# A change to a kernel

A Trainium2 kernel in raw Bass. Each change is traced through the code before it is run; then its result is given, and at the end why.

## The inputs

From the reference program:

~~~python
kernel_name = 'mk_flamingo_gated_d2_seqx_r8_b98d10'
~~~

The reference program's inputs, by name, type and shape:

~~~text
x: float32 [32, 128, 128]
ctx_1024: float32 [32, 128, 128]
g_xattn: float32 [2]
g_ffn: float32 [2]
L0_xattn_Wq: float32 [128, 128]
L0_xattn_bq: float32 [128]
L0_xattn_Wk: float32 [128, 128]
L0_xattn_bk: float32 [128]
L0_xattn_Wv: float32 [128, 128]
L0_xattn_bv: float32 [128]
L0_xattn_Wo: float32 [128, 128]
L0_xattn_bo: float32 [128]
L0_ffn_ln_scale: float32 [128]
L0_ffn_ln_bias: float32 [128]
L0_ffn_attn_w: float32 [128, 128]
L0_ffn_attn_b: float32 [128]
L0_ffn_gate_w: float32 [8, 128]
L0_ffn_w1: float32 [8, 128, 512]
L0_ffn_b1: float32 [8, 512]
L0_ffn_w2: float32 [8, 512, 128]
L0_ffn_b2: float32 [8, 128]
L0_ffn_next_w: float32 [128, 128]
L0_ffn_next_b: float32 [128]
L1_xattn_Wq: float32 [128, 1024]
L1_xattn_Wk: float32 [128, 1024]
L1_xattn_Wv: float32 [128, 1024]
L1_xattn_Wo: float32 [1024, 128]
L1_xattn_bo: float32 [128]
L1_ffn_router_w: float32 [8, 128]
L1_ffn_gate_w: float32 [8, 352, 128]
L1_ffn_up_w: float32 [8, 352, 128]
L1_ffn_down_w: float32 [8, 128, 352]
~~~

## The kernel

This version passes the check below. Parts that the changes do not touch are left out, as marked.

~~~python
from contextlib import ExitStack
import numpy as np
import concourse.bass as bass
from concourse import mybir
ALU = mybir.AluOpType
ACT = mybir.ActivationFunctionType
F32 = mybir.dt.float32
F16 = mybir.dt.float16
BF16 = mybir.dt.bfloat16
I32 = mybir.dt.int32
AX = mybir.AxisListType
P = 128
B = 32
PAIRS = B // 2
# ... lines 15 to 18 left out
E = 8
H0 = 4
# ... lines 21 to 36 left out
    last = None
    for n, (lhsT, rhs) in enumerate(pairs):
        last = nc.tensor.matmul(out, lhsT, rhs, start=start and n == 0, stop=stop and n == len(pairs) - 1,
                                skip_group_check=True)
# ... lines 41 to 43 left out
def prepare(nc, ctx, normed, raw, A, k):
    def sb(name, shape, dt=F32):
        return ctx.enter_context(nc.sbuf_tensor(name, shape, dt))
# ... lines 47 to 50 left out
    k.ident = sb("ident", [P, P])
# ... lines 52 to 62 left out
    k.next_wT = sb("next_wT", [P, P])
    k.ffn_cols = sb("ffn_cols", [P, 4])
    k.b1 = sb("b1", [P, E, H0])
    k.b2 = sb("b2", [P, E])
    k.w1 = sb("w1", [P, E, H0 * P])
    k.w2 = sb("w2", [P, E, H0, P])
# ... lines 69 to 92 left out
    k.norms = Norms(nc, normed, k)
    k.pick_strip = k.norms.shared[:, 1, 1].rearrange("p u n -> p (u n)").bitcast(BF16).rearrange("p (j n) -> p j n", j=4)
# ... lines 95 to 97 left out
    k.norms.xn = k.w_raw[:, 0:8 * P].rearrange("p (w s u n) -> p w s u n", w=2, s=2, u=2)
# ... lines 99 to 107 left out
    with ExitStack() as tmp:
        def tb(name, shape, dt=F32):
            return tmp.enter_context(nc.sbuf_tensor(name, shape, dt))
        def sem(name):
            return tmp.enter_context(nc.semaphore(name))
# ... lines 113 to 118 left out
        with nc.Block() as block:
# ... lines 120 to 127 left out
            def _(pool):
                nc.gpsimd.memset(k.ident[:, :], 0.0).then_inc(const_ready, 1)
                nc.gpsimd.iota(numbers[:, :], pattern=[[P, B]], base=0, channel_multiplier=1).then_inc(numbered, 1)
                pool.wait_ge(const_ready, 1)
                nc.gpsimd.affine_select(out=k.ident[:, :], in_=k.ident[:, :], compare_op=ALU.not_equal, fill=1.0,
# ... lines 133 to 151 left out
            def _(dve):
                nc.vector.memset(k.stack_sel[:, :, :, :, :], 0.0).then_inc(zeroed, 1)
                dve.wait_ge(const_ready, 2)
                nc.vector.tensor_reduce(picks[:, :], k.ident[:, :].rearrange("p (r g) -> p g r", g=G)[:, 0:4, :], AX.X, ALU.add).then_inc(selected, 1)
                dve.wait_ge(zeroed, 1)
                for n, copies in enumerate((slice(0, 4, 2), slice(1, 4, 2), slice(0, 2), slice(2, 4))):
                    nc.vector.tensor_copy(k.stack_sel[:, n, :, copies, :],
                                          k.ident[:, :].rearrange("p (h a d) -> p h a d", h=H, a=1).broadcast_to([P, H, 2, D0])).then_inc(selected, 1)
# ... lines 160 to 187 left out
def load_weights(nc, sp, A, k, batches_done):
# ... lines 189 to 195 left out
    for t, name in ((k.attn_wT, "L0_ffn_attn_w"), (k.next_wT, "L0_ffn_next_w")):
        sp.dma_start(t[:, :], A[name]).then_inc(k.ffn0_landed, 16)
        ffn0 += 16
    for n, name in enumerate(("L0_ffn_ln_scale", "L0_ffn_ln_bias", "L0_ffn_attn_b", "L0_ffn_next_b")):
        sp.dma_start(k.ffn_cols[:, n:n + 1], column(A[name])).then_inc(k.ffn0_landed, 16)
# ... lines 201 to 203 left out
    sp.dma_start(k.w2[:, :, :, :].rearrange("p e c n -> p (e c) n"),
                 A["L0_ffn_w2"].rearrange("e (c p) n -> p (e c) n", p=P)).then_inc(k.ffn0_landed, 16)
    sp.dma_start(k.b1[:, :, :].rearrange("p e c -> p (e c)"), A["L0_ffn_b1"]).then_inc(k.ffn0_landed, 16)
    sp.dma_start(k.b2[:, :], A["L0_ffn_b2"]).then_inc(k.ffn0_landed, 16)
# ... lines 208 to 214 left out
def load_rows(nc, sp, k, i, landed, before=None):
# ... lines 216 to 223 left out
class Norms:
    def __init__(self, nc, ctx, k):
        def sb(name, shape):
            return ctx.enter_context(nc.sbuf_tensor("n_" + name, shape, F32))
        def sem(name):
            return ctx.enter_context(nc.semaphore("n_" + name))
# ... lines 230 to 245 left out
    def statistics(self, dve, g, w, wait=True):
# ... lines 247 to 257 left out
    def deviations(self, pool, g, w, wait=True):
        pool.wait_ge(self.var_ready, 2 * g + 2)
        if wait:
            pool.wait_ge(self.ready, 4 * (g - 1))
        self.nc.gpsimd.tensor_tensor(self.rstd[:, w, :, :], self.var[:, w, :, :], self.half[:, :, :], ALU.pow).then_inc(self.rstd_ready, 1)
# ... lines 263 to 275 left out
def first_attention(nc, A, k):
# ... lines 277 to 280 left out
    with ExitStack() as ctx:
        def sb(name, shape, dt=F32):
            return ctx.enter_context(nc.sbuf_tensor("l0_" + name, shape, dt))
        def sem(name):
            return ctx.enter_context(nc.semaphore("l0_" + name))
# ... lines 286 to 290 left out
        xn = k.norms.shared[:, 0]
# ... lines 292 to 298 left out
        neg_max = k.norms.shared[:, 1, 0]
# ... lines 300 to 304 left out
        heads_out, headsT = (k.norms.shared[:, 0, w, 1, :] for w in range(2))
# ... lines 306 to 308 left out
        names = ("primed bn_done stats_ready norm_step xn_ready cT_hi_ready cT_ready bias_added T_moved T_hi_ready T_lo_ready qk_done qk_hi_ready "
                 "qk_lo_ready v_done V_ready q_stacked k_stacked stack_q stack_k scored max_ready maxT_moved maxT_ready shifted "
                 "exp_done pv_done sums_ready sums_moved inv_ready heads_ready heads_moved headsT_ready projected x_done tokens_landed w_hi_ready").split()
        late_zeroed, tg_ready, wo_scaled, centred, router_moved, router_ready = map(sem, "late_zeroed tg_ready wo_scaled centred router_moved router_ready".split())
        (primed, bn_done, stats_ready, norm_step, xn_ready, cT_hi_ready, cT_ready, bias_added, T_moved, T_hi_ready, T_lo_ready, qk_done, qk_hi_ready,
         qk_lo_ready, v_done, V_ready, q_stacked, k_stacked, stack_q, stack_k, scored, max_ready, maxT_moved, maxT_ready, shifted,
         exp_done, pv_done, sums_ready, sums_moved, inv_ready, heads_ready, heads_moved, headsT_ready, projected, x_done, tokens_landed, w_hi_ready) = map(sem, names)
        def row(t, n):
            return t[:, bass.ds(n, 1), 0:P].rearrange("p a n -> p (a n)")
        def every_step(engine, step):
            for n in range(FIRST, DEEP * LOOP[0]):
                step(n, n, lambda ahead, n=n: 0 <= n + ahead < B)
            with engine.Fori(*LOOP) as i:
# ... lines 322 to 334 left out
        with nc.Block() as block:
            @block.sync
            def _(sp):
# ... lines 338 to 342 left out
                k.ffn0_total = load_weights(nc, sp, A, k, x_done)
# ... lines 344 to 347 left out
            def _(dve):
# ... lines 349 to 405 left out
                def add_to_x(n):
                    dve.wait_ge(projected, n + 1)
                    dve.wait_ge(bias_added, n + 1)
                    nc.vector.tensor_tensor(row(k.x_sb, n), projected_bank(n)[:, 2 * P:3 * P], row(k.x_sb, n), ALU.add).then_inc(x_done, 1)
                def step(n, s, live):
# ... lines 411 to 428 left out
                    if live(-3):
                        add_to_x(n - 3)
# ... lines 431 to 448 left out
                    if isinstance(n, int):
                        if n == FIRST + 1:
                            prime()
                        if n == 0:
                            k.norms.prime()
                        if n in (B - 4, B - 3):
                            dve.wait_ge(k.norms.primed, 2)
                            k.norms.statistics(dve, n - B + 4, n - B + 4, wait=False)
                        if n in (B - 2, B - 1):
                            k.norms.normalised(dve, n - B + 2, n - B + 2)
                        if n in (B - 1, B):
                            k.norms.statistics(dve, n - B + 3, (n - B + 3) % 2)
# ... lines 461 to 464 left out
            def _(pool):
# ... lines 466 to 490 left out
                with pool.Fori(SPLIT_FROM // DEEP, SPLIT_TO // DEEP) as i:
# ... lines 492 to 500 left out
                pool.wait_ge(k.norms.primed, 2)
                for g in range(4):
                    k.norms.deviations(pool, g, g % 2, wait=g > 1)
            @block.scalar
            def _(act):
# ... lines 506 to 513 left out
                def projected_hi(n, s):
                    act.wait_ge(qk_done, n + 1)
                    for m in range(2):
                        nc.scalar.activation(qk_hi[:, s % 2, m, :], front_bank[:, (2 + m) * P:(3 + m) * P], ACT.Identity,
                                             bias=k.bias0[:, m:m + 1]).then_inc(qk_hi_ready, 1)
# ... lines 519 to 548 left out
                for n in range(4):
                    act.wait_ge(k.folded, n // 2 + 1)
                    nc.scalar.activation(k.M_hi[:, there(n), :], k.fold_bank[n][:, :].rearrange("p (h n) -> p h n", h=4), ACT.Identity, scale=k.tg[:, 1:2])\
                        .then_inc(k.M_hi_ready, 1)
            @block.tensor
            def _(pe):
                def transpose(n, s):
                    pe.wait_ge(xn_ready, n + 1)
                    if s >= 1:
                        pe.wait_ge(qk_lo_ready, 2 * n)
                    if s >= 4:
                        pe.wait_ge(V_ready, n - 3)
                    nc.tensor.transpose(front_bank[:, 0:P], xn[:, s % 2, 0, :], k.ident[:, :]).then_inc(T_moved, 1)
# ... lines 562 to 578 left out
                def stack_up(n, s, m, done):
# ... lines 580 to 583 left out
                    if m == 0 and s >= 5:
                        pe.wait_ge(x_done, n - 4)
# ... lines 586 to 600 left out
                def transpose_maxima(n, s, beside):
                    if not beside:
                        pe.wait_ge(max_ready, R * n + R)
                    nc.tensor.transpose(misc_bank[:, 0:P], neg_max[:, s % 2, :], k.ident[:, :]).then_inc(maxT_moved, 1)
# ... lines 605 to 628 left out
                def transpose_sums(n):
                    pe.wait_ge(sums_ready, n + 1)
                    for j in range(4):
                        last = nc.tensor.transpose(sum_bank[:, j * P:j * P + P], sums[:, j * P:j * P + P], k.ident[:, :])
                    last.then_inc(sums_moved, 1)
                def transpose_heads(n, s, beside):
                    pe.wait_ge(heads_ready, n + 1)
                    if not beside and s >= 1:
                        pe.wait_ge(x_done, n)
                    nc.tensor.transpose(misc_bank[:, P:2 * P], heads_out[:, :], k.ident[:, :]).then_inc(heads_moved, 1)
# ... lines 639 to 648 left out
                def step(n, s, live):
# ... lines 650 to 658 left out
                    if live(0):
                        transpose_maxima(n, s, live(1))
                    if live(-2):
                        transpose_sums(n - 2)
                    if isinstance(n, int) and n == B:
                        pe.wait_ge(k.late_landed, 16 * 2)
                        fold(0)
                    if isinstance(n, int) and n == B + 1:
                        fold(1)
                    if live(0):
                        project_values(n, s, live(3))
                    if live(2):
                        stack_up(n + 2, s + 2, 0, q_stacked)
                    if live(3):
                        project(n + 3, live(0))
                    if live(1):
                        score_by_query(n + 1, s + 1, 1)
                    if live(0):
                        score_by_key(n, s, 0)
                    if live(2):
                        stack_up(n + 2, s + 2, 1, k_stacked)
                    if live(-2):
                        transpose_heads(n - 2, s - 2, live(0))
                    if live(-1):
                        weigh(n - 1, s - 1, live(0))
                    if live(4):
                        transpose(n + 4, s + 4)
                    if isinstance(n, int) and n == -1:
                        pe.wait_ge(centred, 3)
                        nc.tensor.transpose(misc_bank[:, 0:E], k.router_c[:, :], k.ident[0:E, 0:E]).then_inc(router_moved, 1)
                for n in range(WARM_UP):
                    nc.tensor.matmul(sum_bank[:, :], k.pick_strip[:, 0, :], k.pick_strip[:, :, :].rearrange("p j n -> p (j n)"),
                                     start=True, stop=True)
                every_step(pe, step)
def first_ffn(nc, A, k, norms):
    with ExitStack() as ctx:
        def sb(name, shape, dt=F32):
            return ctx.enter_context(nc.sbuf_tensor("f0_" + name, shape, dt))
        def sem(name):
            return ctx.enter_context(nc.semaphore("f0_" + name))
        unit = sb("unit", [P, 3])
        znT = sb("znT", [P, 2, 2, 2 * P])
        xaT = sb("xaT", [P, 2 * P])
        hid = sb("hid", [P, H0, 2 * P])
        eoT = sb("eoT", [P, 2 * P])
        outT = sb("outT", [P, 2 * P])
        t_bank, attn_bank, eo_bank, next_bank = (ctx.enter_context(nc.psum_tensor(f"f0_bank{n}", [P, 512], F32)) for n in range(4))
        hid_bank = k.fold_bank
        names = ("primed T_moved T_ready attn_done xa_ready "
                 "hid_done hid_ready eo_done eo_ready next_done outT_ready back_done x_done").split()
        (primed, T_moved, T_ready, attn_done, xa_ready,
         hid_done, hid_ready, eo_done, eo_ready, next_done, outT_ready, back_done, x_done) = map(sem, names)
        with nc.Block() as block:
            @block.sync
            def _(sp):
                for c, (c0, rows) in enumerate(CHUNKS):
                    sp.dma_start(k.downT[0:rows, c, :, :].rearrange("p e n -> p (e n)"), A["L1_ffn_down_w"][c0:c0 + rows, :]).then_inc(k.down_landed, 16)
            @block.vector
            def _(dve):
                nc.vector.memset(unit[:, 0:1], 0.0).then_inc(primed, 1)
                nc.vector.memset(unit[:, 2:3], 0.0).then_inc(x_done, 2)
                dve.wait_ge(k.ffn0_landed, k.ffn0_total)
                def transposed(g, w):
                    dve.wait_ge(T_moved, g + 1)
                    nc.vector.tensor_copy(znT[:, w, 0, :], t_bank[:, 0:2 * P]).then_inc(T_ready, 1)
                    nc.vector.tensor_scalar(znT[:, w, 1, :], t_bank[:, 2 * P:4 * P], k.ffn_cols[:, 0:1], k.ffn_cols[:, 1:2],
                                            ALU.mult, ALU.add).then_inc(T_ready, 1)
                def attended(g, w):
                    dve.wait_ge(T_ready, 2 * g + 1)
                    dve.wait_ge(attn_done, g + 1)
                    nc.vector.scalar_tensor_tensor(out=xaT[:, :], in0=attn_bank[:, 0:2 * P], scalar=k.ffn_cols[:, 2:3],
                                                   in1=znT[:, w, 0, :], op0=ALU.add, op1=ALU.add).then_inc(xa_ready, 1)
                def add_to_x(g):
                    dve.wait_ge(back_done, g + 1)
                    for u in range(2):
                        nc.vector.scalar_tensor_tensor(out=norms.x(2 * g + u), in0=attn_bank[:, (2 + u) * P:(3 + u) * P], scalar=k.tg[:, 2:3],
                                                       in1=norms.x(2 * g + u), op0=ALU.mult, op1=ALU.add).then_inc(x_done, 1)
                k.folded_lo(dve, 2)
                transposed(0, 0)
                k.folded_lo(dve, 3)
# ... lines 739 to 757 stand in the diff
                nc.scalar.activation(unit[:, 1:2], unit[:, 0:1], ACT.Gelu)
                act.wait_ge(k.ffn0_landed, k.ffn0_total)
                def hidden(g, e):
                    for c in range(H0):
                        act.wait_ge(hid_done, H0 * g + c + 1)
# ... lines 763 to 776 stand in the diff
                def transpose(g, w):
                    pe.wait_ge(norms.ready, 4 * g + 4)
                    for s in range(2):
                        for u in range(2):
                            last = nc.tensor.transpose(t_bank[:, (2 * s + u) * P:(2 * s + u + 1) * P], norms.xn[:, w, s, u, :], k.ident[:, :])
                    last.then_inc(T_moved, 1)
                def attend(g, w, back=True):
                    pe.wait_ge(T_ready, 2 * g + 2)
                    if back:
                        pe.wait_ge(x_done, 2 * g)
                    nc.tensor.matmul(attn_bank[:, 0:2 * P], k.attn_wT[:, :], znT[:, w, 1, :], start=True, stop=True).then_inc(attn_done, 1)
                def first_product(g, e):
                    pe.wait_ge(xa_ready, g + 1)
                    for c in range(H0):
                        nc.tensor.matmul(hid_bank[c][:, 0:2 * P], k.w1[:, e, c * P:c * P + P], xaT[:, :],
                                         start=True, stop=True).then_inc(hid_done, 1)
                keep_awake(nc, k, eo_bank, 3)
                transpose(0, 0)
                keep_awake(nc, k, eo_bank, 4)
                attend(0, 0, back=False)
# ... lines 797 to 818 stand in the diff
        def sb(name, shape, dt=F32):
            return ctx.enter_context(nc.sbuf_tensor("l1_" + name, shape, dt))
        def sem(name):
            return ctx.enter_context(nc.semaphore("l1_" + name))
        carrier = sb("carrier", [P, 3])
        taker = sb("taker", [P, 8])
        bn = sb("bn", [P, 2, 6])
        stats = sb("stats", [P, 2, 2])
        work = sb("work", [P, 2, 4])
        xn = sb("xn", [P, 2, P])
        bias_row = sb("bias_row", [P, P])
        T_hi = sb("T_hi", [P, P], F16)
        T_lo = sb("T_lo", [P, P], F16)
        qk_hi = sb("qk_hi", [P, 2, 2, H // 2, P], F16)
        qk_lo = sb("qk_lo", [P, 2, 2, H // 2, P], F16)
        qk = k.w1[:, 0:4, :].rearrange("p (u m) n -> p u m n", u=2)
        Z = sb("Z", [P, 2, H, P + 1])
        neg_max = sb("neg_max", [P, P])
        neg_maxT = sb("neg_maxT", [P, P], BF16)
        probs = sb("probs", [P, H, P])
        inv = sb("inv", [P, H])
        acc = sb("acc", [P, 2, ROW])
        rows = sb("rows", [P, 2, ROW])
        rowsT = sb("rowsT", [P, 2, P])
        row_bn = sb("row_bn", [P, 2, 6])
        row_stats = sb("row_stats", [P, 2, 2])
        row_var = sb("row_var", [P, 2])
        row_mean = sb("row_mean", [P, 2])
        row_half = sb("row_half", [P, 2])
        logits = sb("logits", [P, 2, E])
        best = sb("best", [P, 2])
        equal = sb("equal", [P, 2, E])
        less8 = sb("less8", [P, E])
        first = sb("first", [P, 2])
        onehot = sb("onehot", [P, 2, E], BF16)
        before = sb("before", [P, P], BF16)
        ones = sb("ones", [P, P], BF16)
        ranks = sb("ranks", [P, 3, E])
        place = sb("place", [P, 2, E])
        slot = sb("slot", [P, 2])
        slot_i = sb("slot_i", [P, 2], mybir.dt.uint32)
        region = sb("region", [P, E])
        ends = sb("ends", [P, E])
        tiles_i = sb("tiles_i", [1, E], I32)
        tiles = sb("tiles", [1, E])
        upto = sb("upto", [1, 2, 4 + E])
        skip = sb("skip", [1, E])
        tile_no_i = sb("tile_no_i", [1, LISTED, E], I32)
        tile_no = sb("tile_no", [1, LISTED, E])
        passed = sb("passed", [1, LISTED, E])
        skipped = sb("skipped", [1, LISTED, E])
        owner = sb("owner", [1, LISTED])
        offset = sb("offset", [1, LISTED])
        digit = sb("digit", [1, TILES_STEP])
        digits = sb("digits", [1, LISTED // TILES_STEP, TILES_STEP])
        code = sb("code", [1, LISTED // TILES_STEP])
        tz_bank, qk_bank = (ctx.enter_context(nc.psum_tensor(f"l1_{name}", [P, 512], F32)) for name in ("tz", "qk_bank"))
        a_bank, b_bank, pv_bank = (
            [ctx.enter_context(nc.psum_tensor(f"l1_{name}{n}", [P, 512], F32)) for n in range(2)]
            for name in ("a", "b", "pv"))
        names = ("primed bn_done stats_ready norm_step xn_ready bias_added T_moved T_hi_ready T_lo_ready qk_done qk_ready qk_hi_ready qk_lo_ready "
                 "z_done Z_ready scored max_ready maxT_moved maxT_ready shifted exp_done pv_done inv_ready "
                 "summed x_done consts ones_ready rowsT_moved rowsT_ready routed chosen chose ranked placing slots_ready scattered "
                 "tiling ends_ready first_Z_ready row_primed row_summed row_stats_ready row_var_ready row_rstd_ready row_ready").split()
        (primed, bn_done, stats_ready, norm_step, xn_ready, bias_added, T_moved, T_hi_ready, T_lo_ready, qk_done, qk_ready, qk_hi_ready, qk_lo_ready,
         z_done, Z_ready, scored, max_ready, maxT_moved, maxT_ready, shifted, exp_done, pv_done, inv_ready,
         summed, x_done, consts, ones_ready, rowsT_moved, rowsT_ready, routed, chosen, chose, ranked, placing, slots_ready, scattered,
         tiling, ends_ready, first_Z_ready,
         row_primed, row_summed, row_stats_ready, row_var_ready, row_rstd_ready, row_ready) = map(sem, names)
        FIRST_ORDER = ((1, 0), (1, 1), (0, 0), (0, 1))
        first_T = [b_bank[0][:, n * P:n * P + P] for n in range(2)]
        first_qk = (qk_bank, b_bank[1], qk_bank, b_bank[1])
        SIDE = 2 * (P + 1)
        HALVES = tuple(slice(HD1 * n, HD1 * n + HD1) for n in range(2))
        def row(t, n):
            return t[:, bass.ds(n, 1), 0:P].rearrange("p a n -> p (a n)")
        with nc.Block() as block:
            @block.sync
            def _(sp):
                sp.wait_ge(ends_ready, 5)
# ... lines 899 to 903 left out
            def _(dve):
# ... lines 905 to 920 left out
                nc.vector.memset(acc[:, :, :], 0.0).then_inc(x_done, 2)
# ... lines 922 to 934 left out
                def sums(n, w, m):
# ... lines 936 to 941 left out
                    for h, total in enumerate((row(k.x_sb, n), acc[:, w, 0:P])):
                        j = 2 * m + h
                        if m == 0 and h == 1:
                            dve.wait_ge(x_done, n + 1)
# ... lines 946 to 956 left out
                def rows_summed(j):
                    dve.wait_ge(x_done, 2 * j + 4)
# ... lines 959 to 1014 left out
                dve.wait_ge(x_done, 2)
# ... lines 1016 to 1094 left out
                with dve.Fori(1, PAIRS - 1) as i:
                    for u in range(2):
                        step(2 * i + u, u, i - 1)
                for u in range(2):
                    step(B - 2 + u, u, PAIRS - 2, left=1 - u)
# ... lines 1100 to 1102 left out
                j = PAIRS - 1
# ... lines 1104 to 1123 left out
                dve.wait_ge(placing, 5 * PAIRS)
# ... lines 1125 to 1150 left out
            def _(pool):
# ... lines 1152 to 1158 left out
                def bias(n, column):
                    take(column, xn_ready, n + 1)
                    nc.gpsimd.tensor_tensor(row(k.x_sb, n), row(k.x_sb, n), bias_row[:, :], ALU.add).then_inc(bias_added, 1)
                def deviations(j):
                    pool.wait_ge(row_var_ready, 2 * j + 2)
                    nc.gpsimd.tensor_tensor(rows[:, :, DEVIATION], row_var[:, :], row_half[:, :], ALU.pow).then_inc(row_rstd_ready, 1)
                    pool.wait_ge(row_rstd_ready, j + 1)
                    nc.gpsimd.tensor_tensor(rows[:, :, SHIFT], row_mean[:, :], rows[:, :, DEVIATION], ALU.mult).then_inc(row_ready, 1)
# ... lines 1167 to 1172 left out
                def rows_out(n, u, j=None):
# ... lines 1174 to 1176 left out
                    nc.gpsimd.tensor_tensor(rows[:, u, :].rearrange("p (a n) -> p a n", a=1), k.x_sb[:, bass.ds(n, 1), :],
                                            acc[:, u, :].rearrange("p (a n) -> p a n", a=1), ALU.add).then_inc(x_done, 1)
# ... lines 1179 to 1184 left out
                def pair(i, j=None, last=False):
                    for u in range(2):
                        n = 2 * i + u
                        if j is not None and u == 1:
                            deviations(j)
                        if not last:
                            pool.wait_ge(T_moved, n + 1)
                            normal(n + 2, u)
                            bias(n + 2, 4 + u)
# ... lines 1194 to 1208 left out
                for u in range(2):
                    bias(u, 4 + u)
# ... lines 1211 to 1214 left out
                with pool.Fori(1, PAIRS - 1) as i:
                    pair(i, i - 1)
                pair(PAIRS - 1, PAIRS - 2, last=True)
                deviations(PAIRS - 1)
                scatter(PAIRS - 1)
                pool.wait_ge(scattered, 16 * B)
            @block.scalar
            def _(act):
# ... lines 1223 to 1286 left out
                with act.Fori(0, PAIRS - 1) as i:
# ... lines 1288 to 1298 left out
            def _(pe):
                def transpose(n, w, place=None):
                    pe.wait_ge(xn_ready, n + 1)
                    if place is None:
                        pe.wait_ge(Z_ready, Q * n - Q + 2)
                        place = tz_bank[:, 0:P]
                    nc.tensor.transpose(place, xn[:, w, :], k.ident[:, :]).then_inc(T_moved, 1)
# ... lines 1306 to 1346 left out
                def transpose_maxima(n):
                    pe.wait_ge(max_ready, 4 * n + 4)
                    nc.tensor.transpose(a_bank[0][:, 0:P], neg_max[:, :], k.ident[:, :]).then_inc(maxT_moved, 1)
# ... lines 1350 to 1364 left out
                def route_transpose(j, v):
                    pe.wait_ge(x_done, 2 * j + v + 3)
                    nc.tensor.transpose(pv_bank[1 - v][:, SIDE:SIDE + P], rows[:, v, 0:P], k.ident[:, :]).then_inc(rowsT_moved, 1)
# ... lines 1368 to 1454 left out
                with pe.Fori(1, PAIRS - 1) as i:
                    for u in range(2):
                        step(2 * i + u, u, i - 1)
                for u in range(2):
                    step(B - 2 + u, u, PAIRS - 2, left=1 - u)
# ... lines 1460 to 1463 left out
                pe.wait_ge(x_done, B + 2)
                for v in range(2):
                    route_transpose(PAIRS - 1, v)
                keep_awake(nc, k, b_bank[0], 2)
                route_logits(PAIRS - 1)
                keep_awake(nc, k, b_bank[0], 5)
                route_ranks(PAIRS - 1)
                keep_awake(nc, k, b_bank[0], 4)
                pe.wait_ge(slots_ready, PAIRS)
# ... lines 1473 to 1476 left out
def second_ffn(nc, k, out):
# ... lines 1478 to 1481 left out
    with ExitStack() as ctx:
        def sb(name, shape, dt=F32):
            return ctx.enter_context(nc.sbuf_tensor("f1_" + name, shape, dt))
        def sem(name):
            return ctx.enter_context(nc.semaphore("f1_" + name))
# ... lines 1487 to 1492 left out
        hid = sb("hid", [P, 2, I1])
# ... lines 1494 to 1497 left out
        t_bank, out_bank, *bank = [ctx.enter_context(nc.psum_tensor(f"f1_bank{n}", [P, 512], F32)) for n in range(8)]
        gate_bank, up_bank, hT_bank = bank[0:2], bank[2:4], bank[4:6]
        first_bank = (t_bank, *hT_bank)
        names = ("zeroed taker_ready hn_ready T_moved T_hi_ready T_lo_ready gate_done up_done "
                 "silu_ready hid_ready hidT_moved hidT_ready down_done token_ready result_ready stored_0 stored_1 stored_2").split()
        (zeroed, taker_ready, hn_ready, T_moved, T_hi_ready, T_lo_ready, gate_done, up_done,
         silu_ready, hid_ready, hidT_moved, hidT_ready, down_done, token_ready, result_ready, *stored) = map(sem, names)
# ... lines 1505 to 1511 left out
        with nc.Block() as block:
# ... lines 1513 to 1519 left out
            def _(dve):
# ... lines 1521 to 1528 left out
                def hidden(i, v, w):
                    dve.wait_ge(up_done, U * i + v + 1)
                    dve.wait_ge(silu_ready, U * i + v + 1)
                    nc.vector.tensor_tensor(hid[:, w, :], up_bank[w][:, 0:I1], silu[:, w, :], ALU.mult).then_inc(hid_ready, 1)
# ... lines 1533 to 1541 left out
                def step(i, half_i, p, live):
                    begins = isinstance(i, int) and i == 0
                    for v in range(U):
                        if live(0):
                            hidden(i, v, (p + v) % 2)
# ... lines 1547 to 1576 left out
            def _(act):
                def normalised(i, v, p, half_i=None):
# ... lines 1579 to 1584 left out
                    nc.scalar.activation(hn[:, v, :], row(U * i + v), ACT.Identity, bias=row(U * i + v, SHIFT, SHIFT + 1),
# ... lines 1586 to 1622 left out
            def _(pe):
# ... lines 1624 to 1627 left out
                def transpose(i):
                    pe.wait_ge(hn_ready, U * i + U)
                    for v in range(U):
                        last = nc.tensor.transpose(t_bank[:, v * P:v * P + P], hn[:, v, :], k.ident[:, :])
                    last.then_inc(T_moved, U)
                def first_transpose(v):
                    pe.wait_ge(hn_ready, v + 1)
                    nc.tensor.transpose(first_bank[v][:, 0:P], hn[:, v, :], k.ident[:, :]).then_inc(T_moved, 1)
# ... lines 1636 to 1643 left out
                def transpose_hidden(n, w):
                    pe.wait_ge(hid_ready, n + 1)
                    for c, (c0, height) in enumerate(CHUNKS):
                        last = nc.tensor.transpose(hT_bank[w][0:height, c * P:c * P + P], hid[:, w, c0:c0 + height], k.ident[:, :])
# ... lines 1648 to 1687 left out
def build(nc, A, out):
    with ExitStack() as ctx:
        k = Setup()
        with ExitStack() as normed:
            with ExitStack() as raw, ExitStack() as banks:
# ... lines 1693 to 1695 left out
                first_ffn(nc, A, k, k.norms)
# ... lines 1697 to 1702 left out
def kernel(**inputs):
# ... lines 1704 to 1707 left out
    laid_out = {"ctx_1024": lambda a: a.transpose(2, 0, 1),
# ... lines 1709 to 1715 left out
                "L0_ffn_b1": lambda a: a.reshape(E, H0, P).transpose(2, 0, 1).reshape(P, E * H0),
# ... lines 1717 to 1729 left out
~~~

## The check

Each version is built for the chip and then run in the instruction-level simulator with its race detector on. The run must end, and the outputs must be finite and agree with the reference within bounds. A version can fail by a data race, a semaphore race, a deadlock, NaN or inf, wrong values, a read of memory that it has not written, or a refusal by the build. The simulator fills memory that was never written with NaN and refuses most reads of bytes that still belong to an earlier tile.

## Change 1, to the kernel above

~~~diff
--- before.py
+++ after.py
@@ -739,19 +739,21 @@
                 attended(0, 0)
                 transposed(1, 1)
                 norms.normalised(dve, 2, 0)
-                with dve.Fori(0, 2) as m:
-                    for e in range(E):
-                        g, w = m * E + e, 1 - e % 2
+                for g in range(PAIRS):
+                    w = 1 - g % 2
+                    if g + 1 < PAIRS:
                         attended(g + 1, w)
+                    if g + 2 < PAIRS:
                         transposed(g + 2, 1 - w)
+                    if g + 3 < PAIRS:
                         norms.normalised(dve, g + 3, w)
+                    if g + 4 < PAIRS:
                         norms.statistics(dve, g + 4, 1 - w)
-                        add_to_x(g)
+                    add_to_x(g)
             @block.gpsimd
             def _(pool):
-                with pool.Fori(0, 2) as m:
-                    for e in range(E):
-                        norms.deviations(pool, m * E + e + 4, e % 2)
+                for g in range(4, PAIRS):
+                    norms.deviations(pool, g, g % 2)
             @block.scalar
             def _(act):
                 act.wait_ge(primed, 1)
@@ -763,14 +765,14 @@
                         nc.scalar.activation(hid[:, c, :], hid_bank[c][:, 0:2 * P], ACT.Gelu, bias=k.b1[:, e, c:c + 1])\
                             .then_inc(hid_ready, 1)
                 hidden(0, 0)
-                with act.Fori(0, 2) as m:
-                    for e in range(E):
-                        g = m * E + e
-                        act.wait_ge(eo_done, g + 1)
-                        nc.scalar.activation(eoT[:, :], eo_bank[:, 0:2 * P], ACT.Identity, bias=k.b2[:, e:e + 1]).then_inc(eo_ready, 1)
-                        act.wait_ge(next_done, g + 1)
-                        nc.scalar.activation(outT[:, :], next_bank[:, 0:2 * P], ACT.Gelu, bias=k.ffn_cols[:, 3:4]).then_inc(outT_ready, 1)
-                        hidden(g + 1, (e + 1) % E)
+                for g in range(PAIRS):
+                    e = g % E
+                    act.wait_ge(eo_done, g + 1)
+                    nc.scalar.activation(eoT[:, :], eo_bank[:, 0:2 * P], ACT.Identity, bias=k.b2[:, e:e + 1]).then_inc(eo_ready, 1)
+                    act.wait_ge(next_done, g + 1)
+                    nc.scalar.activation(outT[:, :], next_bank[:, 0:2 * P], ACT.Gelu, bias=k.ffn_cols[:, 3:4]).then_inc(outT_ready, 1)
+                    if g + 1 < PAIRS:
+                        hidden(g + 1, (g + 1) % E)
             @block.tensor
             def _(pe):
                 pe.wait_ge(k.ffn0_landed, k.ffn0_total)
@@ -797,22 +799,26 @@
                 transpose(1, 1)
                 keep_awake(nc, k, eo_bank, 1)
                 first_product(0, 0)
-                with pe.Fori(0, 2) as m:
-                    for e in range(E):
-                        g = m * E + e
-                        for c in range(H0):
-                            pe.wait_ge(hid_ready, H0 * g + c + 1)
-                            last = nc.tensor.matmul(eo_bank[:, 0:2 * P], k.w2[:, e, c, :], hid[:, c, :], start=c == 0, stop=c == H0 - 1)
-                        last.then_inc(eo_done, 1)
+                for g in range(PAIRS):
+                    e = g % E
+                    for c in range(H0):
+                        pe.wait_ge(hid_ready, H0 * g + c + 1)
+                        last = nc.tensor.matmul(eo_bank[:, 0:2 * P], k.w2[:, e, c, :], hid[:, c, :], start=c == 0, stop=c == H0 - 1)
+                    last.then_inc(eo_done, 1)
+                    if g + 1 < PAIRS:
                         attend(g + 1, 1 - e % 2)
+                    if g + 2 < PAIRS:
                         transpose(g + 2, e % 2)
-                        pe.wait_ge(eo_ready, g + 1)
-                        nc.tensor.matmul(next_bank[:, 0:2 * P], k.next_wT[:, :], eoT[:, :], start=True, stop=True).then_inc(next_done, 1)
-                        first_product(g + 1, (e + 1) % E)
-                        pe.wait_ge(outT_ready, g + 1)
-                        for u in range(2):
-                            last = nc.tensor.transpose(attn_bank[:, (2 + u) * P:(3 + u) * P], outT[:, u * P:u * P + P], k.ident[:, :])
-                        last.then_inc(back_done, 1)
+                    pe.wait_ge(eo_ready, g + 1)
+                    nc.tensor.matmul(next_bank[:, 0:2 * P], k.next_wT[:, :], eoT[:, :], start=True, stop=True).then_inc(next_done, 1)
+                    if g + 1 < PAIRS:
+                        first_product(g + 1, (g + 1) % E)
+                    else:
+                        pe.wait_ge(x_done, 2 * PAIRS)
+                    pe.wait_ge(outT_ready, g + 1)
+                    for u in range(2):
+                        last = nc.tensor.transpose(attn_bank[:, (2 + u) * P:(3 + u) * P], outT[:, u * P:u * P + P], k.ident[:, :])
+                    last.then_inc(back_done, 1)
 def second_attention(nc, k):
     Q = 4
     with ExitStack() as ctx:
~~~

### Trace

1. Hunks in order.
- DVE: `dve.Fori(0, 2)` times `range(E)` becomes a Python loop over `PAIRS` (16). `attended`, `transposed`, `normalised` and `statistics` gain guards; `add_to_x(g)` stays unconditional. It touches xaT, znT, norms.xn, norms statistics, x rows, attn_bank, t_bank, xa_ready, T_ready and x_done.
- Pool: `deviations` runs for g = 4..15, formerly 4..19.
- ACT: unrolled, with `hidden(g + 1, ...)` guarded. It touches hid, hid_bank, eoT and outT.
- PE: unrolled, with guards on `attend`, `transpose` and `first_product`, plus an `else` holding `pe.wait_ge(x_done, 2 * PAIRS)`.

2. Trip counts and parities. PAIRS = 32 // 2 = 16 = 2*E, so g covers 0..15 in both versions. The old `1 - e % 2` equals `1 - g % 2`, since 8m is even. Old `m*E+e+4, e%2` equals new `g, g % 2`: for m=0, e=1 the old pair is (5, 1) and the new one is (5, 1). At g = 7 `(g + 1) % E` = 0 and the old `(7 + 1) % 8` = 0. At g = 8, e = 0 either way. Indices agree.

3. Do producers and consumers drop the same groups?
- `attend`: (0,0) before the loop, then 1..15 for g = 0..14. DVE `attended`: 0, then 1..15. Sixteen each.
- `transpose`: 0 and 1, then 2..15 for g = 0..13. `transposed`: 0 and 1, then 2..15.
- `normalised` reaches group 15 at g = 12. PE `transpose(15)` waits `norms.ready` at 64, that is, 4 per group for 16 groups.
- `statistics` covers 4..15 at g = 0..11, and Pool `deviations` covers 4..15.
- `first_product` and `hidden`: 0, then 1..15.
The sets match, so no guarded wait asks for a group that is no longer produced.

4. Pool waits. `deviations(15)` waits `var_ready` at 32 and `ready` at 56. Four increments per group make 56 the end of group 13. DVE issues `normalised(14)` at g = 11 just before `statistics(15)`, so 56 has been reached. For g = 4 the wait is 12, met after `normalised(2, 0)` issued ahead of the loop. The bodies of `statistics` and `normalised` are left out, but their relative order for kept groups is unchanged.

5. First trip. PE g=0: waits hid_ready 1..4, eo_done becomes 1, `attend(1,1)` waits T_ready 4 (from `transposed(1,1)`) and x_done 2, which the primer `then_inc(x_done, 2)` gives. `transpose(2,0)` waits ready 12. ACT gives eo_ready 1, and PE gives next_done 1. `first_product(1,1)` waits xa_ready 2 from DVE `attended(1)`. The back transposes wait outT_ready 1, then back_done is 1. DVE g=0 issues `attended(1)`, `transposed(2)`, `normalised(3)`, `statistics(4)`, then `add_to_x(0)`, which takes x_done to 4. No engine waits on something behind its own wait.

6. Middle trip, g=7. `attend(8, 0)` waits T_ready 18 and x_done 16. `add_to_x(6)` leaves 2+14 = 16, and needs back_done 7 from PE trip 6. ACT calls `hidden(8, 0)`, and PE calls `first_product(8, 0)`. Weights and bias name the same expert.

7. Trips 13 to 15, for deadlock. At g=13 `transpose(15,1)` and `attend(14,0)` run. At g=14 `attend(15,1)` waits T_ready 32, met by `transposed(15)` at DVE g=13, and x_done 30, met by `add_to_x(13)`. `first_product(15,7)` waits xa_ready 16, met by DVE `attended(15)` at g=14. At g=15 the else waits x_done 32: `add_to_x(14)` brings it to 2+30 = 32 and itself needs only back_done 15, raised by PE trip 14. DVE reaches it without passing a later wait. Then ACT gives outT_ready 16, back_done 16 follows and x_done ends at 34.

8. Does anything order the last back transposes against DVE reads of attn_bank? The old trip 15 called `attend(16)`, whose `pe.wait_ge(x_done, 2 * g)` with g=16 was 32. That call is gone. Without it, PE would write columns 2P:4P of attn_bank while `add_to_x(14)` could still be reading them: overwritten data and a same-bank conflict. The added `wait_ge(x_done, 2 * PAIRS)` is the same 32, placed before the back transposes. It closes this.

9. `first_product(16)` also used to wait xa_ready 17, keeping the reader of columns 0:2P off attn_bank. Now the last such reader is `attended(15)`, and `first_product(15)` waited xa_ready 16 in trip 14, ahead of these writes. Closed.

10. Other tail reuse.
- eo_bank at trip 15: PE waited eo_ready 15 in trip 14, so ACT's read is over.
- next_bank: PE waited outT_ready 15.
- outT: ACT rewrites it at g=15 after next_done 16. The Trainium skill's tensor engine page says matmuls complete in program order, so the trip 14 back transposes are complete by then.
- eoT: eo_done 16 follows the trip 14 next matmul in the same way.
- hid is last rewritten by `hidden(15)` after next_done 15, past eo matmul 14.
- t_bank: `transpose(15)` at g=13 comes after `attend(14)`, which waited T_ready 30, both reads of group 14.
- xaT: `attended(15)` waits attn_done 16, behind `first_product(14)` on PE.
- norms.xn half 1: `normalised(15)` at g=12 follows `transposed(14)`, which waited T_moved 15, past the transpose of group 13.

11. DVE tail neighbours. `add_to_x(14)` and `add_to_x(15)` now lie closer together. They touch x rows 28, 29 and then 30, 31, read k.tg, and each waits its own back_done. The statistics of group 15 read rows 30 and 31 at g=11, four trips before the write, and `normalised(15)` does so at g=12; `add_to_x(15)` waits back_done 16, reached only through T_moved 16, `attend(15)` and the rest of the chain, which needs group 15's normalised rows.

12. Does later code rely on the surplus groups 16..19? Those produced xn, znT, xaT, hid and norm scratch for groups past B. The printed second attention reads `row(k.x_sb, n)` with its own `xn`, its own statistics and new semaphores, and `second_attention(nc, k)` receives no norms count. `k.w1`, reused as qk, is only read here. The line after `first_ffn` in build is followed by left-out lines; nothing printed uses the surplus.

13. Semaphore race on x_done: only the DVE raises it, and increments for `add_to_x(15)` need back_done 16, issued behind PE's wait at 32. Value 32 thus means both halves of pair 14. Operands are the same shapes and engines with plain integers, which `attended(0, 0)` and `hidden(0, 0)` already used.

14. Weighing: every surplus producer is dropped with its consumer, and no new memory is used. The riskiest access is the last pair of transposes into attn_bank beside `add_to_x(14)`; `pe.wait_ge(x_done, 2 * PAIRS)` closes it. The forecast is a pass, with small doubt left for the unprinted norms bodies.

Verdict before the run: it passes the check (chance of passing: 93 in 100).

### Result

The version passed the check. It also gave the right result on a Trainium2 chip.

## Why change 1 passed

A near version failed with a data race:

~~~text
PsumBankConflict: PSUM bank conflict (core 0): PE WRITE(f0_bank1) and the earlier DVE READ(f0_bank1) both use PSUM bank 5, partitions 0-31, and nothing orders them: the earlier instruction is DVE instruction #804 and engine PE is only synchronized with DVE instructions through #802.
[cut]
~~~

From that version to this one:

~~~diff
--- before.py
+++ after.py
@@ -814,4 +814,6 @@
                     if g + 1 < PAIRS:
                         first_product(g + 1, (g + 1) % E)
+                    else:
+                        pe.wait_ge(x_done, 2 * PAIRS)
                     pe.wait_ge(outT_ready, g + 1)
                     for u in range(2):
~~~

The risky place is the last PE trip, g = 15. Its back transposes write `attn_bank[:, (2 + u) * P:(3 + u) * P]`, the columns that `add_to_x(14)` reads. The old loop called `attend(g + 1, ...)` unguarded, so its trip 15 waited `x_done` at 2 * 16 = 32. The new guard drops that call and its wait.

Without the added wait, PE's last wait on a DVE-raised semaphore is `xa_ready` at 16, in `first_product(15)` during trip 14. It covers `attended(15)`, which DVE issues ahead of `add_to_x(14)`. Nothing else in trip 15 ties PE to DVE: `hid_ready`, `eo_ready` and `outT_ready` come from ACT.

The `else` branch's `pe.wait_ge(x_done, 2 * PAIRS)` restores 32. The primer gives 2 and groups 0 to 14 give 30, so both reads of `add_to_x(14)` are over.

The near version lacks exactly those two lines. Its message names a PE write and an earlier DVE read of `f0_bank1`, which is `attn_bank`, unordered. The DVE read #804 is likely in `add_to_x(14)`, and #802 likely `attended(15)`.

The deciding rule comes from the Trainium skill's PSUM page and the message: two engines on one bank and quadrant must be ordered. The version passed the simulator and, separately, gave the right result on the chip.

The trace in hindsight. The forecast was right. Step 8 decided it, by finding the wait of 32 lost with `attend(16)` and the added line that restores it; the near run bears this out. Step 9 correctly places `attended(15)` behind `xa_ready` 16. Recounted waits and totals in steps 2 to 11 and 13 agree with the code.

Step 12 has a false phrase: "for groups past B". B is 32; groups 16..19 lie past PAIRS = 16.

Steps 3 and 4 took four `norms.ready` increments per group and the norms bodies from left-out lines, and step 12 could not see the lines after `first_ffn`. The pass settles those doubts for this version.

To carry over. When guards peel surplus calls off the end of an unrolled loop, list the waits inside each dropped call and check whether a kept later write in the last trip, here the back transposes into `attn_bank`, still needs one of them at the same value.
